# A change to a kernel

A Trainium2 kernel in raw Bass. Each change is traced through the code before it is run; then its result is given, and at the end why.

## The inputs

The reference program's inputs, by name, type and shape:

~~~text
x: float32 [64, 64, 256]
cond_64: float32 [64, 64]
fside_16xSxS_0: float32 [16, 64, 64]
mask_BxS_bf1: bool [64, 64]
mask_BxS_bk0: bool [64, 64]
L0_cond_g_norm: float32 [256]
L0_cond_Wq: float32 [256, 1024]
L0_cond_Wkv: float32 [256, 128]
L0_cond_q_scale: float32 [64]
L0_cond_k_scale: float32 [64]
L0_cond_null_attn_bias: float32 [16]
L0_cond_w0: float32 [1, 256]
L0_cond_b0: float32 [256]
L0_cond_g0: float32 [256]
L0_cond_w1: float32 [256, 256]
L0_cond_b1: float32 [256]
L0_cond_g1: float32 [256]
L0_cond_w2: float32 [256, 16]
L0_cond_b2: float32 [16]
L0_cond_Wout: float32 [1024, 256]
L0_cond_g_out: float32 [256]
L0_ffn_W_fc: float32 [1024, 256]
L0_ffn_W_proj: float32 [256, 1024]
L1_cond_g_in: float32 [256]
L1_cond_null_attn_bias: float32 [16]
L1_cond_Wq: float32 [256, 1024]
L1_cond_Wkv: float32 [256, 128]
L1_cond_Wo: float32 [1024, 256]
L1_cond_g_out: float32 [256]
L1_ffn_g1: float32 [256]
L1_ffn_g2: float32 [256]
L1_ffn_Wq: float32 [256, 256]
L1_ffn_Wkc: float32 [64, 256]
L1_ffn_Wvc: float32 [64, 256]
L1_ffn_Wo: float32 [256, 256]
L1_ffn_Wr: float32 [8, 256]
L1_ffn_expert_bias: float32 [8]
L1_ffn_sW1: float32 [256, 256]
L1_ffn_sW2: float32 [256, 256]
L1_ffn_sW3: float32 [256, 256]
L1_ffn_eW1: float32 [8, 256, 256]
L1_ffn_eW2: float32 [8, 256, 256]
L1_ffn_eW3: float32 [8, 256, 256]
~~~

## The kernel

This version passes the check below. Parts that the changes do not touch are left out, as marked.

~~~python
from contextlib import ExitStack
import concourse.bass as bass
import numpy as np
from concourse import mybir
F32 = mybir.dt.float32
F32R = mybir.dt.float32r
BF16 = mybir.dt.bfloat16
U8 = mybir.dt.uint8
I32 = mybir.dt.int32
ALU = mybir.AluOpType
ACT = mybir.ActivationFunctionType
AX = mybir.AxisListType
P = 128
SEQS, S, D = 64, 64, 256
TILES = SEQS * S // P
# ... lines 16 to 19 left out
KVN = 2 * DH + H
FF = 4 * D
FC = FF // P
G4 = 4
GROUPS = TILES // G4
GT = G4 * P
VP, VV = 4, 4
FIRST_LOADS, LAST_LOADS = 16 * 2, 16 * 5
V_USES = 64 * 2 * TILES // VV
LATE = 4
XFULL = 3
TURNED = 3
G2 = 2
QT = G2 * P
QBANKS = CH // 2
PAIRS = TILES // G2
HB = 4
CB = HB * DH // P
QKV = D + 2 * DH
E = 8
EP = E + 1
TOP_K = 2
ROUTED = TOP_K * TILES + E
SHARED_SLOT = 1
FIRST = TILES
# ... lines 45 to 52 stand in the diff
ROW = D + 8
REGION = SEQS * S + P
UNUSED = E * REGION
EW = 3 * KD * D
REL = dict(ln=1, act=2, Tp=3, T=4, mm=5, out=6)
WHOLE = 1.5 * 2.0 ** 23
ORDER = (SHARED_SLOT, 2, 3, 4, 0, 8, 5, 6, 7)
NEG = -1e30
LIF_STEPS, LIF_BETA, LIF_THRESHOLD = 5, 0.9, 1.0
FIRES = LIF_STEPS
def columns(*widths):
    at = 0
    for n in widths:
        yield at, n
        at += n
SMALL = KD + 2 * DH + 1 + H + 2 + 2 * DH
R_SMALL = 5 * D + KD * D + KD * H + 1
def spikes(y):
    one, mem, n = np.float32(1.0), np.float32(0.0), 0
    for _ in range(LIF_STEPS):
        reset = one if mem > np.float32(LIF_THRESHOLD) else np.float32(0.0)
        mem = np.float32(LIF_BETA) * mem + y - reset * np.float32(LIF_THRESHOLD)
        n += int(mem > np.float32(LIF_THRESHOLD))
    return n
def least_with(n):
    low, high = np.float32(0.0).view(np.int32), np.float32(2.0).view(np.int32)
    while high - low > 1:
        mid = (low + high) // 2
        low, high = (low, mid) if spikes(np.int32(mid).view(np.float32)) >= n else (mid, high)
    return float(np.int32(high).view(np.float32))
LEVELS = [least_with(n + 1) for n in range(LIF_STEPS)]
BLK = 2 * TILES
# ... lines 85 to 97 left out
def pipeline(eng, body, begun, ahead, behind, between=None):
    first, last = behind + 1, TILES - ahead
    first += first % 2
    last -= last % 2
    for i in range(begun, first):
        body(i, i % 2)
        if between:
            between(i)
    with eng.Fori(first // 2, last // 2) as pair:
        body(2 * pair, 0)
        body(2 * pair + 1, 1)
    for i in range(last, TILES + behind):
        body(i, i % 2)
        if between:
            between(i)
SPLIT_STEP = [-4, -3, -2, 0, 1, 2, 3, 4, 5] + list(range(10, 28))
def expert_steps(eng, step, first_half=None):
# ... lines 115 to 119 left out
    with eng.Fori((FIRST + 2 * BUFS) // BUFS, end // BUFS) as turn:
        for m in range(BUFS):
            step(BUFS * turn + m, m, "routed")
# ... lines 123 to 134 left out
def build(nc, a, out):
    ctx = ExitStack()
    with ctx:
# ... lines 138 to 168 left out
        def sem(name):
            if name not in sems:
                sems[name] = ctx.enter_context(nc.semaphore(name))
            return sems[name]
# ... lines 173 to 178 left out
        psT = ctx.enter_context(nc.psum_tensor("psT", [P, 2, 512], F32))
        psW = ctx.enter_context(nc.psum_tensor("psW", [P, 512], F32))
        psM = ctx.enter_context(nc.psum_tensor("psM", [P, 512], F32))
# ... lines 182 to 227 left out
        xfull = [sb("attw", "xfull0", [P, KD, P], F32), sb("end", "xfull1", [P, KD, P], F32),
                 [sb(where, f"xfull2{k}", [P, P], F32) for k, where in enumerate(("attw", "end"))]]
# ... lines 230 to 240 left out
        cT = [[sb(where, f"cT{i}{j}", [P, KD, GT], F32R) for j in range(2)] for i, where in enumerate(("ffn_work", "second_cT"))]
# ... lines 242 to 246 left out
        up_bank = (psW[:], psM[:])
# ... lines 248 to 254 left out
        bwr = sb("blk_w", "bwr", [P, KD, E], F32)
# ... lines 256 to 258 left out
        ebias = sb("const", "ebias", [P, E], F32)
# ... lines 260 to 277 left out
        be = sb("blk_w", "be", [P, HB, S], F32)
# ... lines 279 to 294 left out
        logits = sb("const", "logits", [P, TILES, E], F32)
        iota8 = sb("const", "iota8", [P, E], F32)
        before_f = sb("const", "before_f", [P, P], F32)
        before = sb("const", "before", [P, P], BF16)
        ones = sb("const", "ones", [P, P], BF16)
        top_w = [sb("const", f"top_w{i}", [P, TILES], F32) for i in range(TOP_K)]
# ... lines 301 to 303 left out
        rt = [sb("route2", f"rt{i}", [P, TILES, E], F32) for i in range(4)]
        rc = [sb("route", f"rc{i}", [P, TILES], F32) for i in range(5)]
        chosen = sb("route", "chosen", [P, TILES + 1, E], BF16)
        place_of = sb("route", "place_of", [P, TILES, E], F32)
        iota_rows = sb("route", "iota_rows", [P, TILES], F32)
        iota_tile = sb("route", "iota_tile", [P, ROUTED], F32)
        pos = sb("route", "pos", [P, TOP_K, TILES], F32)
        row_place = sb("route", "row_place", [P, TOP_K, TILES], I32)
        next_row = [sb("route", f"next_row{i}", [P, E], F32) for i in range(3)]
        blank_at = sb("route", "blank_at", [P, E], I32)
        n_tiles = sb("route", "n_tiles", [P, E], F32)
        end_tile = [sb("route", f"end_tile{i}", [P, E], F32) for i in range(2)]
# ... lines 316 to 327 left out
        by_end = nc.alloc_sbuf_tensor_at("by_end", [P, ROUTED, E], F32, offset=place["bias"][0] - 4 * K)
        slot_f = [sb("route", f"slot_f{i}", [P, ROUTED], F32) for i in range(2)]
        both = [nc.alloc_sbuf_tensor_at(f"both{i}", [P, G4, TOP_K, D], F32, offset=w_at + 24 * K + 8 * K * i) for i in range(GROUPS)]
        blank = rows[:, BUFS - 1, :]
        sorted_dram = nc.dram_tensor("sorted", (UNUSED + P, ROW), F32, kind="Internal").ap()
        results = nc.dram_tensor("results", (SEQS * S * TOP_K, D), F32, kind="Internal").ap()
# ... lines 334 to 355 left out
        r_rs = sb("relpos", "r_rs", [P, 2], F32)
        r_out = sb("relpos", "r_out", [H, P], F32)
        wn_tmp = sb("relpos", "wn_tmp", [P, H, DH], F32)
        first_q = nc.alloc_sbuf_tensor_at("first_q", [P, KD, INNER], F32, offset=rp + 24 * K)
        rel_dram = nc.dram_tensor("rel_bias", (H, S, P), F32, kind="Internal").ap()
        x_dram = a["x"].rearrange("(t p) d -> p t d", p=P)
        out_dram = out.rearrange("(t p) d -> p t d", p=P)
        LAYERS = (
            dict(n="a", done=0, cosine=True, mask="mask0", g="g_norm", wq="Wq0", wkv="Wkv0", wo="Wout0", nb="nb0"),
            dict(n="c", done=TILES, cosine=False, mask="mask1", g="g_in", wq="Wq1", wkv="Wkv1", wo="Wo1", nb="nb1"),
        )
        LOADED = {"a": 16, "c": 16 * 12}
        COUNTS = dict(loaded=LOADED["a"], braw=48, causal=2, nk=6 + KD, wn=KD, whi=2 * KD + 1,
                     wlo=KD + 1, mask=1)
        def nth(L, name, n):
            return n + COUNTS[name] if L["done"] else n
        def given_q(L):
            return first_q if L["cosine"] else raw_q
        def x_bank(t):
            return psT[:, t, 0:D] if t < 2 else psM[:, 0:D]
        def read_back(g):
            if g < VV:
                return sem(f"arrived{g}"), V_USES * (2 if g < 2 else 1) + 16
            return sem(f"y_in{g}"), 16
        def xf_bank(i):
# ... lines 381 to 389 stand in the diff
        block = ctx.enter_context(nc.Block())
        @block.sync
        def _(sp):
            def load_layer(L):
                ld = sem("l_loaded")
                if L["cosine"]:
                    sp.dma_start(small[:], a["small"]).then_inc(sem("f_loaded"), 16)
                    sp.dma_start(first_q[:], a[L["wq"]].rearrange("(k p) n -> p k n", p=P)).then_inc(sem("f_loaded"), 16)
                    sp.dma_start(r_small[:], a["r_small"]).then_inc(sem("rel_loaded"), 16)
                    sp.dma_start(wkvn[:, :, 0:2 * DH], a[L["wkv"]].rearrange("(k p) n -> p k n", p=P)).then_inc(ld, 16)
                    sp.dma_start(X[:, 4:TILES, :], x_dram[:, 4:TILES, :]).then_inc(sem("x_in1"), 16)
                    for b in range(2):
                        seq = a[L["mask"]].rearrange("(t b) j -> b t j", b=2)[b:b + 1]
                        for half in range(2):
                            row = half * S + b * (S // 2)
                            sp.dma_start(mask_w[row:row + S // 2, :, :], seq.to_broadcast([S // 2, TILES, S // 4])).then_inc(sem("d_loaded"), 16)
                    sp.dma_start(raw_o[:], a[L["wo"]].rearrange("(k p) n -> p k n", p=P)).then_inc(sem("d_loaded"), 16)
                    return
                sp.dma_start(gcol[:], a[L["g"]].rearrange("(k p) -> p k", p=P), allow_slow_non_contiguous=True).then_inc(ld, 16)
                sp.dma_start(nkb[:], a["null"][0:1, :].to_broadcast([P, DH])).then_inc(ld, 16)
                sp.dma_start(nvb[:], a["null"][1:2, :].to_broadcast([P, DH])).then_inc(ld, 16)
                for half in range(2):
                    sp.dma_start(nvcol[half * DH:(half + 1) * DH, :], a["null"][1:2, :].rearrange("o d -> d o"),
                                 allow_slow_non_contiguous=True).then_inc(ld, 16)
                for b in range(2):
# ... lines 415 to 421 left out
            def load_ffn(t):
# ... lines 423 to 425 left out
                elif t == TILES - 2:
                    sp.wait_ge(sem("t_sp"), TILES - G2)
                    sp.dma_start(raw_fc[:], a["Wfc"].rearrange("(k p) n -> p k n", p=P)).then_inc(sem("f_loaded"), 16)
            def load_block(t):
# ... lines 430 to 436 left out
                sp.dma_start(ebias[:], a["ebias"].rearrange("(o e) -> o e", o=1).to_broadcast([P, E])).then_inc(ld, 16)
# ... lines 438 to 468 left out
            def load_expert(p, slot, done):
                w13 = raw_w[:, slot, 1, 0:2 * KD * D].rearrange("p (k w n) -> p k w n", k=KD, w=2)
                for j, w in enumerate(("W1", "W3")):
# ... lines 472 to 482 left out
                        sp.dma_start(bvv[par][half * DH:(half + 1) * DH, b, :],
                                     v_all[b * S:(b + 1) * S, t, :]).then_inc(sem(f"arrived{par}"), 16)
            for t in range(2):
                spread_block_v(t, t)
            with sp.Fori(1, TILES // 2) as pair:
                spread_block_v(2 * pair, 0)
                spread_block_v(2 * pair + 1, 1)
            sp.wait_ge(sem("t_qp"), 2 * BLK + TILES)
            sp.wait_ge(sem("e_whi"), 3)
            load_expert(2, SHARED_SLOT + 2, sem("e_first"))
            sp.wait_ge(sem("const_pool"), BLANK)
            sp.dma_start(sorted_dram[UNUSED:UNUSED + P, :], blank).then_inc(sem("blanked"), 16)
            sp.wait_ge(sem("d_R"), TILES)
            sp.wait_ge(sem("d_lg"), TILES)
            sp.wait_ge(sem("d_xfa"), TILES)
            for p in (3, EP - 1, EP - 2):
                load_expert(p, (p + 1) % EP, sem("e_rest"))
            for p in range(4, EP - 2):
                load_expert(p, p + 1, sem("e_last"))
            def row_number(table, n, last):
                return nc.values_load_multi_w_load_instructions(
                    table[0:1, n:n + 1], engines=(mybir.EngineType.SP,), min_val=0, max_val=last,
                    skip_runtime_bounds_check_because="it is the first of 128 rows in an expert's region")[1][0]
            sp.wait_ge(sem("r_given"), 4)
            for e in range(E):
                at = row_number(blank_at, e, UNUSED - P)
                sp.dma_start(sorted_dram[bass.ds(at, P), :], blank).then_inc(sem("blanked"), 16)
            sp.wait_ge(sem("blanked"), 16 * (E + 1))
            sp.wait_ge(sem("x_sent"), 16 * TOP_K * TILES)
            for r in range(ROUTED):
                if r >= BUFS:
                    sp.wait_ge(sem("e_xTp"), FIRST + r - BUFS + 1)
                    sp.wait_ge(sem("e_idx"), r - BUFS + 1)
                at = row_number(tile_row, r, UNUSED)
                sp.dma_start(rows[:, r % BUFS, :], sorted_dram[bass.ds(at, P), :]).then_inc(sem(f"e_rows{r % BUFS}"), 16)
            for m in range(BUFS):
                sp.wait_ge(sem(f"e_stored{m}"), 16 * ROUTED // BUFS)
            for g in range(GROUPS):
                sp.dma_start(both[g][:].rearrange("p j k d -> p (j k d)"),
                             results.rearrange("(p g n) d -> g p (n d)", g=GROUPS, p=P)[g]).then_inc(read_back(g)[0], 16)
            for g in range(GROUPS):
                sp.wait_ge(sem("y_acc"), g + 1)
                sp.dma_start(out_dram[:, G4 * g:G4 * g + G4, :], X[:, G4 * g:G4 * g + G4, :]).then_inc(sem("stored"), 16)
            sp.wait_ge(sem("stored"), 16 * GROUPS)
        @block.gpsimd
        def _(pool):
            c = sem("const_pool")
            nc.gpsimd.memset(ident[:], 0.0).then_inc(c, 1)
            nc.gpsimd.memset(mhalf[:], -0.5).then_inc(c, 1)
            nc.gpsimd.memset(ln_eps[:], 1e-5).then_inc(c, 1)
            nc.gpsimd.memset(rms_eps[:], 1e-6).then_inc(c, 1)
            nc.gpsimd.iota(r_pos[:], pattern=[[0, 1]], base=S - 1, channel_multiplier=-1,
                           allow_small_or_imprecise_dtypes=True).then_inc(c, 1)
            nc.gpsimd.memset(before_f[:], 1.0).then_inc(c, 1)
            nc.gpsimd.memset(ones[:], 1.0).then_inc(c, 1)
            nc.gpsimd.memset(ind[:], 0.0).then_inc(c, 1)
            nc.gpsimd.memset(pick[:], 0.0).then_inc(c, 1)
# ... lines 540 to 652 left out
            def block_step(i, par):
# ... lines 654 to 675 left out
                if live(t):
                    mean_root(1, t, par, ss1, ms1, r1, "d_nx")
                t = i + 3
                if live(t):
                    pool.wait_ge(sem("d_X0"), t + 1)
                    nc.gpsimd.tensor_tensor(O[:, t, :], O[:, t, :], gout1[:], ALU.mult).then_inc(sem("d_X"), 1)
            def block_begins(i):
                if i == TILES + 1:
                    pool.wait_ge(sem("t_sp"), 2 * TILES)
                    nc.gpsimd.memset(blank, 0.0).then_inc(sem("const_pool"), 1)
                    pool.wait_ge(sem("const_pool"), CONSTANTS + 1)
                    nc.gpsimd.memset(blank[:, D:D + 1], float(NOWHERE)).then_inc(sem("const_pool"), 1)
                elif i == TILES + LATE - 2:
                    for n in range(-4, 1):
                        block_step(n, n % 2)
            attention(LAYERS[1], block_begins)
            def numbers(i):
                if i == 6:
                    pool.wait_ge(sem("t_oev"), 2 * TILES)
                    nc.gpsimd.memset(xf_all[:, :, D:ROW], 0.0).then_inc(sem("const_pool"), 1)
                    pool.wait_ge(sem("const_pool"), BLANK + 1)
                    nc.gpsimd.iota(xf_all[:, :, D], pattern=[[TOP_K, TILES]], base=0, channel_multiplier=TOP_K * TILES,
                                   allow_small_or_imprecise_dtypes=True).then_inc(sem("const_pool"), 1)
                elif i == 8:
                    pool.wait_ge(sem("t_bm"), TILES)
# ... lines 701 to 717 stand in the diff
                nc.gpsimd.indirect_dma_start(out=results, out_offset=bass.IndirectOffsetOnAxis(ap=idx[m][:], axis=0),
                                             in_=result[m][:], in_offset=None, bounds_check=SEQS * S * TOP_K - 1,
                                             oob_is_err=False).then_inc(sem(f"e_stored{m}"), 16)
            with pool.Fori(0, ROUTED // BUFS) as turn:
                for m in range(BUFS):
                    store_result(BUFS * turn + m, m)
        @block.scalar
        def _(act):
            def split_hi(L):
                n = L["n"]
                act.wait_ge(sem("l_loaded"), nth(L, "loaded", LOADED[n]))
                act.wait_ge(sem("l_wn"), nth(L, "wn", KD))
                for k in range(KD):
                    nc.scalar.activation(wkvn[:, k, :], wkvn[:, k, :], ACT.Copy, scale=gcol[:, k:k + 1]).then_inc(sem("l_whi"), 1)
            def split_q_hi(L, k):
                nc.scalar.activation(wq[0][:, k, :], given_q(L)[:, k, :], ACT.Copy, scale=gcol[:, k:k + 1]).then_inc(sem("l_whi"), 1)
            def split_out_hi():
                nc.scalar.activation(wout[0][:], raw_o[:], ACT.Copy).then_inc(sem("l_whi"), 1)
            def rel_silu(k):
                act.wait_ge(sem("rel_turn"), 5 * k + REL["ln"])
                nc.scalar.activation(r_h[:], r_h[:], ACT.Silu).then_inc(sem("rel_turn"), 1)
            def rel_transposed(k):
                act.wait_ge(sem("rel_turn"), 5 * k + REL["Tp"])
                nc.scalar.activation(r_hT[:], psW[:, 0:D], ACT.Copy).then_inc(sem("rel_turn"), 1)
            def attention(L, between):
# ... lines 743 to 756 left out
                def probabilities_out(t):
                    if live(t):
                        act.wait_ge(sem("t_pTp"), done + t + 1)
                        reach(act, sem("t_pv"), done + t)
                        nc.scalar.activation(pT[:], psT[:].rearrange("p a (c q) -> p (a c) q", q=P), ACT.Copy).then_inc(sem("t_pT"), 1)
                def output_hi(t):
                    if live(t):
                        reach(act, sem("t_wo"), done + t)
                        act.wait_ge(sem("t_pv"), done + t + 1)
                        for b in range(2):
                            nc.scalar.activation(oT[0][:, :, b * S:b * S + S], psT[:, b, :].rearrange("p (c q) -> p c q", q=S),
# ... lines 768 to 772 left out
                def step(i):
# ... lines 774 to 776 left out
                    if live(t):
                        act.wait_ge(sem("t_kTp"), done + t + 1)
                        reach(act, sem("t_sp"), done + t)
                        nc.scalar.activation(kT[:], psM[:, 0:P], ACT.Copy, scale=ksc[:, 0:1]).then_inc(sem("t_kT"), 1)
                        if L["cosine"] and t % G2 == 0:
                            act.wait_ge(sem("t_ssm"), i + 1)
                            reach(act, sem("t_qmx"), t // G2)
                            for half, bank in enumerate((psM, psW)):
                                ins = nc.scalar.activation(qss[:].rearrange("p j (c a) -> p j c a", a=2)[:, :, :, half],
                                                           bank[:, SS:512].rearrange("p (j c) -> p j c", c=CH), ACT.Copy)
# ... lines 787 to 789 left out
                    if live(t):
                        act.wait_ge(sem("t_kvp"), done + t + 1)
                        reach(act, sem("t_null"), done + t - SN + 1)
                        nc.scalar.activation(sn[t % SN][0:S, :], psM[0:S, 2 * DH:KVN], ACT.Copy)
                        for half in range(2):
                            nc.scalar.activation(sn[t % SN][S:P, :].rearrange("p (c a) -> p c a", a=2)[:, :, half],
                                                 psM[S:P, 2 * DH:KVN].rearrange("p (c a) -> p c a", a=2)[:, :, 1 - half], ACT.Copy)
                        if not L["cosine"]:
                            reach(act, sem("t_kTp"), done + t)
                            nc.scalar.activation(kn[:], psM[:, 0:DH].unsqueeze(1).to_broadcast([P, 2, DH]), ACT.Copy).then_inc(sem("t_kn"), 1)
                        reach(act, sem("t_vp"), done + t)
                        nc.scalar.activation(kvs[:], psM[:, 0:2 * DH], ACT.Copy).then_inc(sem("t_kvs"), 1)
# ... lines 802 to 823 left out
                    if not L["cosine"] and i == TILES + LATE - 2:
                        for n in range(-4, -1):
                            block_step(n, n % 2)
                    elif not L["cosine"] and i == TILES + LATE - 1:
                        block_step(-1, 1)
                        block_step(0, 0)
# ... lines 830 to 854 left out
            def ffn_in_hi(g, par):
                act.wait_ge(sem("f_cTp"), g + 1)
                reach(act, sem("f_up"), FC * (g - 1))
                nc.scalar.activation(cT[par][0][:], psT[:], ACT.Copy).then_inc(sem("f_chi"), 1)
            def second_layer(i):
# ... lines 860 to 865 left out
                elif i == 0:
                    act.wait_ge(sem("d_loaded"), LAST_LOADS)
                    split_out_hi()
                elif i == TILES - 2:
                    act.wait_ge(sem("f_loaded"), FIRST_LOADS + 32)
                    nc.scalar.activation(wpr[0][:], raw_pr[:], ACT.Copy).then_inc(sem("f_whi"), 1)
                elif i == TILES + 1:
# ... lines 873 to 889 left out
            def ffn(g, par, last=False):
                for f in range(FC):
# ... lines 892 to 898 left out
                    elif last and f == 3:
                        split_q_hi(LAYERS[1], 1)
                    elif last and f == 4:
                        split_hi(LAYERS[1])
                    elif last and f == 5:
# ... lines 904 to 920 left out
            def block_step(i, par):
# ... lines 922 to 928 left out
                if live(t):
                    act.wait_ge(sem("t_pv"), BLK + t + 1)
                    reach(act, sem("t_wo"), BLK + t)
                    nc.scalar.activation(boT[0][:], psM[:, 0:D].rearrange("p (k q) -> p k q", q=P), ACT.Copy).then_inc(sem("t_ohi"), 1)
                t = i - 4
                if live(t):
                    act.wait_ge(sem("t_pTp"), BLK + t + 1)
                    reach(act, sem("t_pv"), BLK + t)
                    nc.scalar.activation(bpT[:], psT[:, 1, 0:D].rearrange("p (k q) -> p k q", q=P), ACT.Copy).then_inc(sem("t_pT"), 1)
# ... lines 938 to 943 left out
                if live(t):
                    nc.scalar.activation(xf_all[:, t, 0:D], xf[:], ACT.Copy).then_inc(sem("d_xfa"), 1)
# ... lines 946 to 950 left out
                if live(t):
                    act.wait_ge(sem("t_qTp"), t + 1)
                    reach(act, sem("t_sp"), BLK + t)
                    nc.scalar.activation(bqT[:], psT[:, 0, 0:D].rearrange("p (k q) -> p k q", q=P), ACT.Copy)
                    nc.scalar.activation(bkT[:], psT[:, 0, D:D + P], ACT.Copy, scale=float(DH) ** -0.5).then_inc(sem("t_kT"), 1)
# ... lines 956 to 975 left out
            def split_expert(n, part):
                if (n, part) == (0, 0):
                    act.wait_ge(sem("e_first"), 2 * 48)
                elif (n, part) == (2, 0):
                    act.wait_ge(sem("e_first"), 3 * 48)
                elif (n, part) == (3, 0):
                    act.wait_ge(sem("e_rest"), 3 * 48)
                elif (n, part) == (5, 0):
                    act.wait_ge(sem("e_rest"), 3 * 48)
                elif (n, part) == (6, 0):
# ... lines 986 to 990 left out
            def expert_step(i, m, shared=None):
# ... lines 992 to 998 left out
                if kind(t, shared):
                    act.wait_ge(sem("e_xTp"), t + 1)
                    reach(act, sem("e_up"), t - 1)
                    nc.scalar.activation(exT[par][0][:], psT[:, 1, 0:D].rearrange("p (k q) -> p k q", q=P), ACT.Copy).then_inc(sem("e_xhi"), 1)
                t = i - 4
                if kind(t, shared) == "routed":
                    act.wait_ge(sem("e_dn"), t + 1)
                    n = (m - 4 - FIRST) % BUFS
                    reach(act, sem(f"e_stored{n}"), stored(t - FIRST, n))
                    nc.scalar.activation(result[n][:], psW[:, 0:D], ACT.Copy).then_inc(sem("e_out"), 1)
                t = i - 3
                if kind(t, shared):
                    act.wait_ge(sem("e_hTp"), t + 1)
                    reach(act, sem("e_dn"), t)
                    nc.scalar.activation(ehT[0][:], psT[:, 0, 0:D].rearrange("p (k q) -> p k q", q=P), ACT.Copy).then_inc(sem("e_hhi"), 1)
            def first_half(i):
                if i in BELOW:
                    b = BELOW.index(i)
                    tiles = slice(*BATCHES[b])
                    act.wait_ge(sem("r_exp_in"), b + 1)
                    nc.scalar.activation(rt[0][:, tiles, :], rt[0][:, tiles, :], ACT.Exp).then_inc(sem("r_exp"), 1)
                elif i == ENDS:
                    act.wait_ge(sem("r_exp_in"), 3)
                    nc.scalar.activation(rc[4][:], rc[4][:], ACT.Exp).then_inc(sem("r_exp"), 1)
                for piece in range(3 * EP):
                    if SPLIT_STEP[piece] == i:
                        split_expert(piece // 3, piece % 3)
# ... lines 1026 to 1032 stand in the diff
                act.wait_ge(*read_back(g))
                for k in ((0, 1) if g % 2 else (1,)):
                    for j in range(G4):
                        t = G4 * g + j
                        ins = nc.scalar.activation(both[g][:, j, k, :], both[g][:, j, k, :], ACT.Copy, scale=top_w[k][:, t:t + 1])
                ins.then_inc(sem("y_scaled"), 1)
            expert_steps(act, expert_step, first_half)
            for g in range(GROUPS):
                scale_results(g)
        @block.vector
        def _(dve):
            def null_key(L):
                n = L["n"]
                dve.wait_ge(sem("l_loaded"), nth(L, "loaded", LOADED[n]))
                nk = sem("l_nk")
                if L["cosine"]:
                    nc.vector.tensor_tensor(junk[:], nkb[:], nkb[:], ALU.mult).then_inc(nk, 1)
                    nc.vector.tensor_tensor(qsrow[:], qsrow[:], ksrow[:], ALU.mult).then_inc(nk, 1)
                    nc.vector.tensor_tensor(ksc[:], ksc[:], qsc[:], ALU.mult).then_inc(nk, 1)
                    dve.wait_ge(nk, nth(L, "nk", 3))
                    nc.vector.tensor_reduce(tiny[:, 0:1], junk[:], AX.X, ALU.add).then_inc(nk, 1)
                    nc.vector.tensor_scalar(ksc[:], ksc[:], float(DH) ** 0.5, None, ALU.mult)
                    dve.wait_ge(nk, nth(L, "nk", 4))
                    nc.vector.tensor_scalar(tiny[:, 1:2], tiny[:, 0:1], 1e-24, None, ALU.max).then_inc(sem("nk_turn"), 1)
                    dve.wait_ge(sem("nk_turn"), 2)
                    nc.vector.tensor_scalar(nkb[:], nkb[:], tiny[:, 2:3], float(DH) ** 0.5, ALU.mult, ALU.mult).then_inc(nk, 1)
# ... lines 1059 to 1099 left out
            def attention(L, start, between):
                done = L["done"]
                def output_lo(t):
                    if live(t):
                        reach(dve, sem("t_wo"), done + t)
                        for b in range(2):
                            dve.wait_ge(sem("t_ohi"), 2 * (done + t) + b + 1)
                            nc.vector.scalar_tensor_tensor(oT[1][:, :, b * S:b * S + S], psT[:, b, :].rearrange("p (c q) -> p c q", q=S),
                                                           nvcol[:, 0:1], oT[0][:, :, b * S:b * S + S].bitcast(F32),
                                                           ALU.add, ALU.subtract).then_inc(sem("t_olo"), 1)
# ... lines 1110 to 1258 left out
            def second_layer(i):
                if i == 0:
                    masks(LAYERS[0])
                elif i == 1:
                    split_out_lo(LAYERS[0])
                elif i == TILES - 1:
                    dve.wait_ge(sem("f_whi"), 1)
                    nc.vector.tensor_tensor(wpr[1][:], raw_pr[:], wpr[0][:].bitcast(F32), ALU.subtract).then_inc(sem("f_wlo"), 1)
                elif i == TILES + 1:
# ... lines 1268 to 1271 left out
                elif i == TILES + LATE - 2:
# ... lines 1273 to 1281 left out
            def ffn_in_lo(g, par):
                dve.wait_ge(sem("f_chi"), g + 1)
                nc.vector.tensor_tensor(cT[par][1][:], psT[:], cT[par][0][:].bitcast(F32), ALU.subtract).then_inc(sem("f_clo"), 1)
# ... lines 1285 to 1339 left out
            def block_step(i, par):
# ... lines 1341 to 1364 left out
                if live(t):
                    dve.wait_ge(sem("t_ohi"), 2 * BLK + t + 1)
                    nc.vector.tensor_tensor(boT[1][:], psM[:, 0:D].rearrange("p (k q) -> p k q", q=P),
                                            boT[0][:].bitcast(F32), ALU.subtract).then_inc(sem("t_olo"), 1)
# ... lines 1369 to 1384 left out
                if live(t):
                    dve.wait_ge(sem("d_r2"), t + 1)
                    reach(dve, sem("d_xfTp"), t)
                    reach(dve, sem("d_xfa"), t)
# ... lines 1389 to 1399 left out
            def last_group(i):
# ... lines 1401 to 1404 left out
                if i == TILES + 1:
                    dve.wait_ge(sem("t_oev"), TILES + 8)
                    block_step(-4, 0)
# ... lines 1408 to 1415 left out
                elif i == TILES + LATE - 2:
                    for n in (-3, -2, -1, 0):
                        block_step(n, n % 2)
# ... lines 1419 to 1436 left out
            def below_maximum(b):
                low, high = BATCHES[b]
                tiles = slice(low, high)
                dve.wait_ge(sem("d_lg"), high)
# ... lines 1441 to 1447 left out
            def wide(v, b):
                low, high = BATCHES[b]
                return v[:, low:high].unsqueeze(2).to_broadcast([P, high - low, E])
            def every_tile(v, b):
                low, high = BATCHES[b]
                return v.unsqueeze(1).to_broadcast([P, high - low, E])
            def probabilities(b):
                tiles = slice(*BATCHES[b])
# ... lines 1456 to 1459 left out
            def choose(b, n):
                tiles = slice(*BATCHES[b])
# ... lines 1462 to 1466 left out
                then(nc.vector.scalar_tensor_tensor(left, left, float(E), index, ALU.mult, ALU.add))
                then(nc.vector.tensor_reduce(expert, left, AX.X, ALU.min))
                then(nc.vector.tensor_tensor(is_it, index, expert.unsqueeze(2).to_broadcast([P, tiles.stop - tiles.start, E]), ALU.is_equal))
# ... lines 1470 to 1483 left out
            ends = end_tile[(E.bit_length() - 1) % 2]
            def places(b):
                low, high = BATCHES[b]
                tiles = slice(low, high)
# ... lines 1488 to 1490 left out
                for k in range(TOP_K):
# ... lines 1492 to 1494 left out
                nc.vector.tensor_copy(row_place[:, :, tiles], pos[:, :, tiles]).then_inc(sem("r_placed"), 1)
                then(nc.vector.tensor_tensor(next_row[b + 1][:], total, next_row[b][:], ALU.add))
            def tile_ends():
                by_rows = rt[0][:].rearrange("p t e -> p (t e)").rearrange("p (e n) -> p e n", e=E)
                then(nc.vector.tensor_copy(blank_at[:], next_row[2][:]))
                then(nc.vector.tensor_tensor(next_row[2][:], next_row[2][:], next_row[0][:], ALU.subtract))
                then(nc.vector.tensor_tensor(by_rows, next_row[2][:].unsqueeze(2).to_broadcast([P, E, TILES]),
                                             iota_rows[:].unsqueeze(1).to_broadcast([P, E, TILES]), ALU.is_gt))
                then(nc.vector.tensor_reduce(end_tile[0][:], by_rows, AX.X, ALU.add))
                e_src, step = 0, 1
                while step < E:
                    nc.vector.tensor_copy(end_tile[1 - e_src][:, 0:step], end_tile[e_src][:, 0:step])
                    then(nc.vector.tensor_tensor(end_tile[1 - e_src][:, step:E], end_tile[e_src][:, step:E],
                                                 end_tile[e_src][:, 0:E - step], ALU.add))
                    e_src, step = 1 - e_src, 2 * step
            def tile_slots():
                begun = ends[:].unsqueeze(1).to_broadcast([P, ROUTED, E])
                then(nc.vector.tensor_tensor(by_end[:], iota_tile[:].unsqueeze(2).to_broadcast([P, ROUTED, E]), begun, ALU.is_ge))
# ... lines 1513 to 1519 left out
                then(nc.vector.tensor_scalar(slot_f[1][:], tile_expert[:], float(E - 1), -float(EP), ALU.is_ge, ALU.mult))
# ... lines 1521 to 1526 left out
            def expert_step(i, m, shared=None):
# ... lines 1528 to 1534 left out
                if kind(t, shared):
                    dve.wait_ge(sem("e_xhi"), t + 1)
                    nc.vector.tensor_tensor(exT[par][1][:], psT[:, 1, 0:D].rearrange("p (k q) -> p k q", q=P),
# ... lines 1538 to 1544 left out
                    nc.vector.tensor_tensor(x, psW[:, 0:D], x, ALU.add).then_inc(sem("e_out"), 1)
                t = i - 3
                if kind(t, shared):
                    dve.wait_ge(sem("e_hhi"), t + 1)
                    nc.vector.tensor_tensor(ehT[1][:], psT[:, 0, 0:D].rearrange("p (k q) -> p k q", q=P),
                                            ehT[0][:].bitcast(F32), ALU.subtract).then_inc(sem("e_hlo"), 1)
            def first_half(i):
                if i in BELOW:
                    below_maximum(BELOW.index(i))
                elif i in FIRST_CHOICE:
                    probabilities(FIRST_CHOICE.index(i))
                    choose(FIRST_CHOICE.index(i), 0)
                elif i in SECOND_CHOICE:
                    choose(SECOND_CHOICE.index(i), 1)
                elif i in PLACES:
                    places(PLACES.index(i))
                elif i == ENDS:
                    tile_ends()
                elif i == SLOTS:
                    tile_slots()
                elif i == TOP_WEIGHTS:
                    top_weights()
                for piece in range(3 * EP):
                    if SPLIT_STEP[piece] == i:
                        split_expert(piece // 3, piece % 3)
# ... lines 1570 to 1576 stand in the diff
            pipeline(dve, block_step, 2, 4, BEHIND, merged)
            def sum_results(g):
                x = X[:, G4 * g:G4 * g + G4, :]
                dve.wait_ge(*read_back(g))
                if g % 2:
                    dve.wait_ge(sem("y_scaled"), g + 1)
                    nc.vector.tensor_tensor(x, x, both[g][:, :, 0, :], ALU.add).then_inc(sem("y_half"), 1)
                else:
                    for j in range(G4):
                        t = G4 * g + j
                        ins = nc.vector.scalar_tensor_tensor(X[:, t, :], both[g][:, j, 0, :], top_w[0][:, t:t + 1], X[:, t, :], ALU.mult, ALU.add)
                    ins.then_inc(sem("y_half"), 1)
                    dve.wait_ge(sem("y_scaled"), g + 1)
                dve.wait_ge(sem("y_half"), g + 1)
                nc.vector.tensor_tensor(x, x, both[g][:, :, 1, :], ALU.add).then_inc(sem("y_acc"), 1)
            expert_steps(dve, expert_step, first_half)
            dve.wait_ge(sem("e_out"), ROUTED + TILES)
            for g in range(GROUPS):
                sum_results(g)
        @block.tensor
        def _(pe):
            def attention(L, between):
                done = L["done"]
                first_bank = QBANKS * PAIRS * (done // TILES)
                def query_bank(i, cc):
# ... lines 1602 to 1609 left out
                    for h in range(2):
                        c = 2 * n + h
                        for k in range(KD):
                            for j, (u, w) in enumerate(PASSES):
# ... lines 1614 to 1616 left out
                def query_squares(i):
# ... lines 1618 to 1622 left out
                    for cc in range(2):
                        for h in range(2):
                            for j in range(G2):
                                for half in range(2):
                                    for b in range(2):
                                        at = SS + j * CH + 2 * (n + cc) + h
                                        f = slice(half * DH, half * DH + DH)
                                        mm = nc.tensor.matmul((psM, psW)[half][b * S:b * S + S, at:at + 1],
# ... lines 1631 to 1633 left out
                def probabilities_turned(t):
                    if live(t):
                        pe.wait_ge(sem("t_pn"), done + t + 1)
                        reach(pe, sem("t_olo"), 2 * (done + t))
                        for c in range(CH):
                            mm = nc.tensor.transpose(psT[:, c // 4, c % 4 * P:c % 4 * P + P],
                                                     pn[t % 2][:, 2 * c:2 * c + 2, :].rearrange("p a j -> p (a j)"), ident[:])
                        mm.then_inc(sem("t_pTp"), 1)
                def step(i):
# ... lines 1643 to 1647 left out
                    if live(t):
                        pe.wait_ge(sem("t_kn"), done + t + 1)
                        nc.tensor.transpose(psM[:, 0:P], kn[:].rearrange("p a d -> p (a d)"), ident[:]).then_inc(sem("t_kTp"), 1)
                    query_bank(i, 0)
                    t = i
                    if live(t):
                        g, at = t // G2, slice(t % G2 * P, t % G2 * P + P)
                        reach(pe, sem("t_kT"), done + t)
# ... lines 1656 to 1659 left out
                        for k in range(KD):
                            mm = nc.tensor.matmul(psM[:, 0:KVN], xfull[2][k][:] if t % XFULL == 2 else xfull[t % XFULL][:, k, :], wkvn[:, k, :],
# ... lines 1662 to 1670 left out
                    if L["cosine"] and i == TILES + LATE - 1:
                        pe.wait_ge(sem("t_olo"), 2 * TILES)
                        ffn_in(0)
                    if not L["cosine"] and i == TILES + LATE - 1:
                        block_step(0, 0)
                    t = i - LATE
                    if live(t):
# ... lines 1678 to 1681 left out
                        for u in range(2):
                            if u:
                                pe.wait_ge(sem("t_olo"), 2 * (done + t) + 2)
# ... lines 1685 to 1690 left out
                    if live(t):
                        g, at = t // G2, t % G2 * P
                        reach(pe, sem("t_left"), done + t)
                        pe.wait_ge(sem("t_kT"), done + t + 1)
# ... lines 1695 to 1714 left out
                    if live(t):
                        pe.wait_ge(sem("t_pT"), done + t + 1)
                        pe.wait_ge(sem(f"arrived{t % VV}"), v_there(done, t))
                        for b in range(2):
                            for half in range(2):
                                f = slice(half * S, half * S + S)
                                slot = slice((half ^ b) * S, (half ^ b) * S + S)
                                mm = nc.tensor.matmul(psT[f, b, :], vv[t % VV][slot, b, :], pT[slot, :, b * S:b * S + S],
# ... lines 1723 to 1753 left out
            def ffn_in(g):
                pe.wait_ge(sem("f_c0"), g + 1)
                reach(pe, sem("f_clo"), g)
                for k in range(KD):
                    for j in range(G4):
                        mm = nc.tensor.transpose(psT[:, k, j * P:j * P + P], c0[:, j, k * P:k * P + P], ident[:])
# ... lines 1760 to 1765 left out
            def ffn_up(g, par, f):
# ... lines 1767 to 1770 left out
                for k in range(KD):
                    for j, (u, w) in enumerate(PASSES):
# ... lines 1773 to 1775 left out
            def ffn_down(g, par, f):
# ... lines 1777 to 1780 left out
                for t in range(G4):
                    for j, (u, w) in enumerate(PASSES):
# ... lines 1783 to 1786 left out
            def ffn(g, par, last=False):
                for f in range(FC - 2):
# ... lines 1789 to 1792 left out
                    elif f == FC - 4:
# ... lines 1794 to 1817 left out
            def block_step(i, par):
                t = i - 6
                if live(t):
                    pe.wait_ge(sem("t_olo"), 2 * BLK + t + 1)
# ... lines 1822 to 1824 left out
                    for c in range(CB):
                        for j, (u, w) in enumerate(PASSES):
# ... lines 1827 to 1830 left out
                if live(t):
                    vpar = (par + 1) % 2
                    apart(pe, (sem("t_pT"), BLK + t + 1),
                              (sem(f"arrived{vpar}"), V_USES + spread(t, vpar)),
                              (sem("t_olo"), 2 * BLK + t))
                    o = psM[:, 0:D].rearrange("p (c b q) -> p c b q", b=2, q=S)
# ... lines 1837 to 1843 left out
                if live(t):
                    apart(pe, (sem("t_kT"), BLK + t + 1),
# ... lines 1846 to 1855 left out
                if live(t):
                    pe.wait_ge(sem("t_pn"), BLK + t + 1)
                    reach(pe, sem("t_pT"), BLK + t)
                    for c in range(CB):
                        mm = nc.tensor.transpose(psT[:, 1, c * P:c * P + P],
# ... lines 1861 to 1883 left out
                if live(t):
                    pe.wait_ge(sem("t_kn"), BLK + t + 1)
                    reach(pe, sem("t_kT"), BLK + t)
                    for c in range(CB):
                        nc.tensor.transpose(psT[:, 0, c * P:c * P + P], bq[:, c * P:c * P + P], ident[:])
                    nc.tensor.transpose(psT[:, 0, D:D + P], bk[:].rearrange("p a d -> p (a d)"), ident[:]).then_inc(sem("t_qTp"), 1)
                t = i - 1
                if live(t):
                    pe.wait_ge(sem("t_xlo"), BLK + t + 1)
                    reach(pe, sem("t_vp"), BLK + t)
                    for k in range(KD):
                        for j, (u, w) in enumerate(PASSES):
# ... lines 1896 to 1915 left out
            def expert_step(i, m, shared=None):
# ... lines 1917 to 1927 left out
                if kind(t, shared):
# ... lines 1929 to 1932 left out
                    else:
                        tile = xf_all[:, tokens(t), :]
                        if isinstance(t, int) and t < BEGUN:
                            pe.wait_ge(sem("d_xfa"), t + 1)
# ... lines 1937 to 1939 left out
                    for k in range(KD):
                        mm = nc.tensor.transpose(psT[:, 1, k * P:k * P + P], tile[:, k * P:k * P + P], ident[:])
                    mm.then_inc(sem("e_xTp"), 1)
                t = i - 4
                if kind(t, shared):
# ... lines 1945 to 1949 left out
                    for c in range(KD):
                        for j, (u, w) in enumerate(PASSES):
# ... lines 1952 to 1955 left out
                if kind(t, shared):
                    pe.wait_ge(sem("e_h"), t + 1)
                    reach(pe, sem("e_hlo"), t)
                    for c in range(KD):
                        mm = nc.tensor.transpose(psT[:, 0, c * P:c * P + P], eh[other][:, c * P:c * P + P], ident[:])
                    mm.then_inc(sem("e_hTp"), 1)
                t = i - 1
                if kind(t, shared):
                    if isinstance(t, int) and t == 0:
                        pe.wait_ge(sem("d_xff"), MERGE - 9)
                        pe.wait_ge(sem("t_vp"), BLK + TILES)
                    if isinstance(t, int) and t in (0, FIRST):
                        pe.wait_ge(sem("e_wlo"), 3 * EP if t else 3)
                    pe.wait_ge(sem("e_xlo"), t + 1)
                    reach(pe, sem("e_h"), t - 1)
                    for k in range(KD):
                        for j, (u, w) in enumerate(PASSES):
                            mm = nc.tensor.matmul(psQ[:, other, :], exT[other][u][:, k, :], weights[:, bass.ds(w13_at + w * EW + 2 * k * D, 2 * D)],
                                                  start=(k == 0 and j == 0), stop=(k == KD - 1 and j == 2))
                    mm.then_inc(sem("e_up"), 1)
            def first_half(i):
                if i == BEGUN:
                    pe.wait_ge(sem("d_xfa"), TILES)
                if i in RANK:
                    rank(RANK.index(i))
# ... lines 1981 to 1988 stand in the diff
                    mm = nc.tensor.matmul(bank[:, t + 1:n + 1, :], ones[:], chosen[:, low + t:low + t + 1, :].to_broadcast([P, n - t, E]),
                                          start=False, stop=(t == n - 1), skip_group_check=True)
                mm.then_inc(sem("r_ranked"), 1)
# ... lines 1992 to 1997 stand in the diff
def layout(inputs):
    c = np.ascontiguousarray
    i = {k: np.asarray(v) for k, v in inputs.items()}
    both_orders = lambda v: c(np.stack([v, v.reshape(CH, 2)[:, ::-1].reshape(H)]))
    first = lambda name, s: c(np.concatenate([i[s][None], i[name]], axis=0).transpose(0, 2, 1))
    rows = lambda v: np.broadcast_to(v.reshape(1, -1), (P, v.size))
    by_part = lambda v: v.reshape(KD, P, -1).transpose(1, 0, 2).reshape(P, -1)
    twice = lambda v: np.tile(v.reshape(DH, 1), (P // DH, 1))
    null = i["cond_64"][0:2]
    q_scale, k_scale = i["L0_cond_q_scale"].reshape(DH), i["L0_cond_k_scale"].reshape(DH)
    small = np.concatenate([by_part(i["L0_cond_g_norm"]), rows(null[0]), rows(null[1]), twice(null[1]),
                            np.repeat(both_orders(i["L0_cond_null_attn_bias"]), S, axis=0), twice(k_scale), twice(q_scale),
                            rows(k_scale), rows(q_scale)], axis=1)
    r_small = np.concatenate([rows(i[f"L0_cond_{n}"]) for n in ("w0", "b0", "g0", "b1", "g1")]
                             + [by_part(i["L0_cond_w1"]), by_part(i["L0_cond_w2"]), np.resize(i["L0_cond_b2"], (P, 1))], axis=1)
    return {
        "x": c(i["x"].reshape(SEQS * S, D)), "null": c(i["cond_64"]), "fside": c(i["fside_16xSxS_0"]),
        "mask0": c(i["mask_BxS_bf1"]).view(np.int32), "mask1": c(i["mask_BxS_bk0"]).view(np.int32),
        "small": c(small), "r_small": c(r_small), "Wq0": c(i["L0_cond_Wq"]), "Wkv0": c(i["L0_cond_Wkv"]),
        "Wout0": c(i["L0_cond_Wout"]),
        "g_out0": c(i["L0_cond_g_out"]), "Wfc": c(i["L0_ffn_W_fc"].T), "Wproj": c(i["L0_ffn_W_proj"].T),
        "g_in": c(i["L1_cond_g_in"]), "nb1": both_orders(i["L1_cond_null_attn_bias"]), "Wq1": c(i["L1_cond_Wq"]),
        "Wkv1": c(i["L1_cond_Wkv"]), "Wo1": c(i["L1_cond_Wo"]), "g_out1": c(i["L1_cond_g_out"]),
        "g1": c(i["L1_ffn_g1"]), "g2": c(i["L1_ffn_g2"]),
        "Wqkv": c(np.concatenate([i["L1_ffn_Wq"], i["L1_ffn_Wkc"], i["L1_ffn_Wvc"]], axis=0).T),
# ... lines 2023 to 2036 left out
~~~

## The check

Each version is built for the chip and then run in the instruction-level simulator with its race detector on. The run must end, and the outputs must be finite and agree with the reference within bounds. A version can fail by a data race, a semaphore race, a deadlock, NaN or inf, wrong values, a read of memory that it has not written, or a refusal by the build. The simulator fills memory that was never written with NaN and refuses most reads of bytes that still belong to an earlier tile. The race detector takes semaphore waits and drains, with what follows from them, as order. Queue order serves between TensorE's matmuls and transposes, except in the row-tile case below; on another engine it does not order a compute instruction's write after an earlier compute instruction's read, whatever the distance. It also counts as data races, when nothing orders them, two engines on one PSUM bank and 32-partition quadrant, reads included; two matmuls from different row tiles of one tiling mode into one bank and quadrant; and two Pool instructions in which different Q7 cores both read or both write the same 16 partitions, the cores being counted from each operand's start partition. A wait on an engine's compute instruction covers its earlier compute instructions. Most reads of SBUF or PSUM bytes last written under another tensor's name are refused, padding included.

## Change 1, to the kernel above

~~~diff
--- before.py
+++ after.py
@@ -45,8 +45,9 @@
 MERGE = TILES + 4
 BEHIND = 10
 BEGUN = TILES + BEHIND - MERGE
-BATCHES = ((0, 3 * TILES // 4), (3 * TILES // 4, TILES))
-BELOW, FIRST_CHOICE, SECOND_CHOICE, RANK, PLACES = (-3, 5), (-2, 6), (-1, 7), (1, 8), (2, 9)
+BATCHES = ((0, 20), (20, TILES))
+BELOW, FIRST_CHOICE, SECOND_CHOICE, RANK, PLACES = (-6, 5), (-5, 6), (-4, 7), (-2, 8), (-1, 9)
+IN_FLIGHT = 2
 ENDS, SLOTS, TOP_WEIGHTS = 10, 11, 12
 NOWHERE = 1 << 20
 BUFS = 8
@@ -381,9 +382,12 @@
             return psS[:, 0, 0:D] if isinstance(i, int) and i >= MERGE else psQ[:, 0, D:2 * D]
         def logit_bank(i):
             return psS[:, 1, 0:E] if isinstance(i, int) and i >= MERGE else psW[:, D:D + E]
+        def rank_columns(b):
+            n = BATCHES[b][1] - BATCHES[b][0]
+            return (psM[:] if b else psT[:, 0, :])[:, 0:(n + 1) * E]
         def rank_bank(b):
             n = BATCHES[b][1] - BATCHES[b][0]
-            v = psM[:, 0:(n + 1) * E].rearrange("p (t e) -> p t e", e=E)
+            v = rank_columns(b).rearrange("p (t e) -> p t e", e=E)
             return v[:, 0:n, :], v[:, n, :]
         def swapped(v):
             return v[S:P].rearrange("p (c a) j -> p c a j", a=2)
@@ -701,17 +705,25 @@
                     for what, step, n in ((iota8, 1, E), (iota_rows, P, TILES), (iota_tile, 1, ROUTED)):
                         nc.gpsimd.iota(what[:], pattern=[[step, n]], base=0, channel_multiplier=0,
                                        allow_small_or_imprecise_dtypes=True).then_inc(sem("const_pool"), 1)
-            pipeline(pool, block_step, 1, 4, 10, numbers)
+                elif TILES + 4 <= i < TILES + 7:
+                    send_tile(i - TILES - 4)
             def send(t, k):
+                before_it = TOP_K * t + k - IN_FLIGHT + 1
+                if before_it > 0:
+                    pool.wait_ge(sem("x_sent"), 16 * before_it)
                 nc.gpsimd.indirect_dma_start(out=sorted_dram, out_offset=bass.IndirectOffsetOnAxis(ap=row_place[:, k, t:t + 1], axis=0),
                                              in_=xf_all[:, t, :], in_offset=None, bounds_check=UNUSED - 1,
                                              oob_is_err=False).then_inc(sem("x_sent"), 16)
-            for b, (low, high) in enumerate(BATCHES):
-                pool.wait_ge(sem("r_placed"), b + 1)
-                pool.wait_ge(sem("d_xfa"), high)
-                for t in range(low, high):
-                    for k in range(TOP_K):
-                        send(t, k)
+            def send_tile(t):
+                for b, (low, high) in enumerate(BATCHES):
+                    if t == low:
+                        pool.wait_ge(sem("r_placed"), b + 1)
+                        pool.wait_ge(sem("d_xfa"), high)
+                for k in range(TOP_K):
+                    send(t, k)
+            pipeline(pool, block_step, 1, 4, 10, numbers)
+            for t in range(3, TILES):
+                send_tile(t)
             def store_result(r, m):
                 apart(pool, (sem("e_idx"), r + 1),
                             (sem("e_out"), FIRST + r + 1))
@@ -1026,7 +1038,7 @@
             def merged(i):
                 if i >= MERGE:
                     expert_step(i - MERGE, (i - MERGE) % BUFS, kind(i - MERGE, None))
-                if i >= TILES:
+                if i >= TILES - 4:
                     first_half(i - MERGE)
             pipeline(act, block_step, 1, 4, BEHIND, merged)
             def scale_results(g):
@@ -1570,7 +1582,7 @@
             def merged(i):
                 if i >= MERGE:
                     expert_step(i - MERGE, (i - MERGE) % BUFS, kind(i - MERGE, None))
-                if i >= TILES:
+                if i >= TILES - 4:
                     first_half(i - MERGE)
             block_step(1, 1)
             dve.wait_ge(sem("t_oev"), 2 * TILES)
@@ -1981,8 +1993,11 @@
             def rank(b):
                 low, high = BATCHES[b]
                 n = high - low
-                bank = psM[:, 0:(n + 1) * E].rearrange("p (t e) -> p t e", e=E)
-                pe.wait_ge(sem("t_olo"), 2 * BLK + TILES)
+                bank = rank_columns(b).rearrange("p (t e) -> p t e", e=E)
+                if b == 0:
+                    pe.wait_ge(sem("t_kT"), BLK + TILES)
+                else:
+                    pe.wait_ge(sem("t_olo"), 2 * BLK + TILES)
                 pe.wait_ge(sem("r_given"), b + 2)
                 nc.tensor.matmul(bank, before[:], chosen[:, low:high + 1, :], start=True, stop=False, skip_group_check=True)
                 for t in range(n):
@@ -1992,6 +2007,7 @@
             def merged(i):
                 if i >= MERGE:
                     expert_step(i - MERGE, (i - MERGE) % BUFS, kind(i - MERGE, None))
+                if i >= TILES - 4:
                     first_half(i - MERGE)
             pipeline(pe, block_step, 1, 4, BEHIND, merged)
             expert_steps(pe, expert_step, first_half)
~~~

### Trace

1. Hunks in order.
 - Constants: BATCHES becomes (0,20),(20,32). The b=0 steps move to BELOW -6, FIRST_CHOICE -5, SECOND_CHOICE -4, RANK -2, PLACES -1. IN_FLIGHT = 2 is new.
 - `rank_columns(b)`: rank 0 moves to `psT[:, 0, :]`, rank 1 stays in `psM`.
 - Pool: `numbers` sends tiles 0 to 2 at i = 36 to 38. `send` waits on `x_sent`. The remaining tiles go after the pipeline.
 - ACT and DVE: `first_half` runs from i = TILES - 4.
 - PE: `rank(0)` waits on `t_kT` rather than `t_olo`, and `first_half` is called from i = 28.

2. Step numbers. TILES = 32, MERGE = 36. In `pipeline`, ahead = 4 gives last = 28, so `between` is called for i = 28..41. `first_half(i - 36)` now covers -8..5. With b = 0: BELOW at i = 30, FIRST_CHOICE at 31, SECOND_CHOICE at 32, RANK at 34, PLACES at 35. The smallest SPLIT_STEP is -4, at i = 32, so ACT and DVE run no split piece twice or earlier. On PE the added calls at i = 28..35 meet only RANK -2, since BEGUN = 6 lies later.

3. Are 20 logits ready at i = 30? `below_maximum(0)` has `dve.wait_ge(sem("d_lg"), high)`, with high = 20. With BEHIND = 10 the oldest stage at step 30 is tile 20, so tiles 0..19 have been issued by then. Before the change i = 33 needed 24, the stage at that step being tile 23. The new batch has one tile more of slack. ACT's Exp at 30 waits for `r_exp_in` 1, which DVE gives after its block_step(30), and ACT has issued its own block_step(30) by then. No cycle appears there.

4. Can `rank(0)` at i = 34 hang? It needs `r_given` 2, which the moved choices at i = 31 and 32 lead up to; the increments themselves are left out. It also needs `t_kT` = BLK + 32. PE's last `t_qTp` transpose belongs to tile 31 and has been issued before the rank, because `between` follows the body. ACT reads it with `nc.scalar.activation(bkT[:], psT[:, 0, D:D + P]...)` and increments `t_kT`. Those instructions do not need the rank. DVE's places come at i = 35, after it. That chain terminates.

5. Who else touches bank psT[:, 0]? In the block, printed lines use columns 0:D + P for q and k, read by ACT. The wait on the last `t_kT` covers both reads, since a wait on an ACT instruction covers earlier ones. The probability transposes use psT[:, 1], a different bank. Rank 0 writes (20 + 1) * 8 = 168 fp32 columns, inside 512. Its first matmul has start=True over all 168, and the later ones with start=False stay within those, so has_written is set where sums accumulate. No other accumulation group is printed in that bank.

6. The next writer of psT[:, 0] is the expert `e_hTp` transpose, likely first at i = 38 for tile 0. It waits for `e_h` 1. DVE's `places(0)` read of the rank comes at i = 35. The line that increments `e_h` is left out; if DVE makes it, the wait covers the places read, because the first expert product cannot come before i = 37. Rank 1 keeps psM with 13 * 8 = 104 columns and its old wait.

7. The matmul reads `chosen[:, low:high + 1, :]`, now rows 0..20, so row 20 must be zero when rank 0 runs, as row 24 had to be before. The initialisation is left out. Likewise `rt` in "route2" is written from i = 30 rather than 33; the placement is left out. The "route" region is already written by pool iotas at i = 8, after `t_bm` reaches TILES. Neither point yields a printed failure.

8. Pool closures. `numbers` names `send_tile`, defined before `pipeline(pool, ...)` is called, so the name resolves. i = 36, 37, 38 send tiles 0, 1, 2, then `range(3, TILES)` sends the rest. Tile 0 waits for `r_placed` 1 and `d_xfa` 20, tile 20 for `r_placed` 2 and `d_xfa` 32. Each tile goes once, so 64 sends make SP's total 16 * TOP_K * TILES correct. DVE places at i = 35 does not depend on pool step 37, so the waits at 36 do not lock. Indices within the tables stay distinct, as before.

9. Now the throttle by hand. Send n = 2t + k has before_it = n - 1. n = 0 gives -1, no wait. n = 1 gives 0, no wait. n = 2 gives 1: `pool.wait_ge(sem("x_sent"), 16)`. At that moment sends 0 and 1 are both outstanding, and both increment `x_sent` by 16. Is completion of send 0 known to come first? The printed code puts nothing between them. The Trainium skill's DMA page says that two DMAs through the same engine and queue are not ordered in completion, and that two in flight on one semaphore can fill each other's count; it asks for one semaphore per in-flight slot. So the value 16 can be met by send 0, by send 1, or by a mixture.

10. Middle trip: n = 20 waits for 16 * 19 = 304. Sends 0..19 have been issued, for 320 if all are done. The earlier wait for 288 did not single out which was missing, so again either outstanding send can supply the value. Last: n = 63 waits for 992 with 63 issued, 1008 possible. Every wait from n = 2 on leaves one send open.

11. Does anything make this harmless? No data hangs on the wait; it only bounds the queue, and SP's final wait for the full 1024 is exact, so results are unaffected. Yet the semaphore check concerns which increments meet a wait, not what data it guards. Elsewhere the kernel keeps such streams apart: `e_rows{r % BUFS}`, `e_stored{m}`, `arrived{par}`, and the third `e_first` load held until `e_whi` 3. In the old code `x_sent` was only awaited in full. The new partial waits are the first of their kind on this semaphore.

12. Weighing. Bank reuse, step order and send coverage close on printed lines, apart from the unseen `e_h`, `chosen` and route2 lines. The partial waits on `x_sent` are present on every schedule, first at pool step i = 37, send n = 2. The forecast is a semaphore race on `x_sent`; the main doubt is whether the detector takes pool-queue DMAs as completing in order.

Verdict before the run: it fails with a semaphore race (chance of passing: 27 in 100).

### Result

The version failed with a semaphore race.

~~~text
SemaphoreRace: Pool (I-3201) waits for semaphore $130 x_sent >= 16, which can be met by Pool (I-3187) (incremented it to 16) and also by Pool (I-3190) (incremented it to 32): on hardware the wait may pass after either.
~~~

## Trying a fix

Step 9 found this: I-3201 is the wait for 16 before send 2, and I-3187 and I-3190 are likely sends 0 and 1, both open on $130. A repair must make each wait count every send issued; waiting once per IN_FLIGHT sends does that and keeps two open.

~~~diff
--- before.py
+++ after.py
@@ -709,6 +709,6 @@
                     send_tile(i - TILES - 4)
             def send(t, k):
-                before_it = TOP_K * t + k - IN_FLIGHT + 1
-                if before_it > 0:
+                before_it = TOP_K * t + k
+                if before_it > 0 and before_it % IN_FLIGHT == 0:
                     pool.wait_ge(sem("x_sent"), 16 * before_it)
                 nc.gpsimd.indirect_dma_start(out=sorted_dram, out_offset=bass.IndirectOffsetOnAxis(ap=row_place[:, k, t:t + 1], axis=0),
~~~

Send 2 now waits for 32 with two sends issued, send 4 for 64, send 62 for 992. Odd sends do not wait. Each wait takes the full count, later increments come after it, and SP's 1024 still holds. No semaphore is added and nothing new can lock. The doubt left is a fault that the race hid: the zero row chosen[:, 20], the route2 placement, or the reuse of psT bank 0 after places(0), all resting partly on left-out lines. Chance of passing: 77 in 100.

The patched version passed the check.

The pass confirms that the race on `x_sent` is gone and that no second fault lay behind it for the check; the patched version was not run on a chip. The patch cures the fault for the check but orders more than needed: send 2 now waits for send 1 as well as send 0, and so on for each pair. Two in flight remains the limit, but the rolling overlap across pairs is given up. The sentence before the patch, that a repair must make each wait count every send issued, was too strict: with one semaphore for each of the two slots, send n could wait only for send n - 2, and the rolling overlap would stay.

## Why change 1 failed

Between DMA increments such as these, a wait for at least a count is safe only if every increment that it did not count is ordered after the wait or after those it counted. The Trainium skill's DMA page supplies the ground: DMAs in flight together are not ordered in completion. Before the change the only printed wait on this semaphore was SP's full `16 * TOP_K * TILES`, which leaves no increment out. That line still guards the reads of `sorted_dram`; the ambiguity loosened only the limit of two in flight.

On a chip. Only the checker objects to this; by the code and the pages no harm to the result on a chip follows (not run).

The trace in hindsight. The forecast was right, and step 9 decided it. Step 2 is incomplete where it says "`between` is called for i = 28..41": `pipeline` also calls it from `begun` to 11, where `merged` does nothing. Recounted, steps 9 and 10 hold: 304 against 320, and 992 against 1008. Step 5 is too wide where it says "No other accumulation group is printed in that bank": the `nc.tensor.matmul(psT[f, b, :], ...)` of `attention` writes that bank for b = 0. It is issued before `pipeline(pe, block_step, ...)`, so it comes before the rank in PE's queue, and the forecast does not change. Step 6's "first at i = 38" is one step early: the transpose for tile 0 comes at i = 39, by a stage offset that is left out, as is the `e_h` increment; steps 4 and 7 also rested on left-out lines. The result settles step 12's doubt: the detector does not take Pool-queue DMAs as completing in order. One semaphore per slot, which step 9 quotes, is not the only remedy: the patched version keeps one semaphore and lets each wait count all the sends issued. It also keeps the moved batches and rank bank, so in the simulator the matters of steps 3 to 8 cause no failure, though the pass does not confirm each step number in them.

To carry over. When a change adds a wait to limit DMAs in flight, count how many may be outstanding on that semaphore at the wait. If the wait leaves out an increment that is ordered neither after the wait nor after the increments it counts, it is a race, even where no data depends on it.
